# A change to a kernel

A Trainium2 kernel in raw Bass. Each change is traced through the code before it is run; then its result is given, and at the end why.

## The inputs

The reference program's inputs, by name, type and shape:

~~~text
x: float32 [8, 512, 256]
itok_B_0_8: int32 [8]
condB_tauraws: float32 [8]
cond_256: float32 [8, 64]
condB_bn2: float32 [8]
cond_1024: float32 [8, 256]
L0_cond_W1: float32 [10, 256, 64]
L0_cond_b1: float32 [10, 64]
L0_cond_W2: float32 [10, 64, 256]
L0_cond_b2: float32 [10, 256]
L0_cond_gamma: float32 [10, 256]
L0_cond_beta: float32 [10, 256]
L0_ffn_Wg: float32 [8, 256]
L0_ffn_W1: float32 [8, 256, 1024]
L0_ffn_b1: float32 [8, 1024]
L0_ffn_W2: float32 [8, 1024, 256]
L0_ffn_b2: float32 [8, 256]
L1_cond_tau_ctx: float32 []
L1_cond_Wg: float32 [256, 512]
L1_cond_bg: float32 [256]
L1_cond_Wn1: float32 [64, 256]
L1_cond_bn1: float32 [64]
L1_cond_Wsoma: float32 [256, 256]
L1_cond_bsoma: float32 [256]
L1_cond_Wtemp: float32 [256, 256]
L1_cond_btemp: float32 [256]
L1_cond_Wout: float32 [256, 256]
L1_cond_gamma: float32 [256]
L1_cond_beta: float32 [256]
L1_ffn_router_w: float32 [64, 256]
L1_ffn_w_gate: float32 [64, 256, 192]
L1_ffn_w_up: float32 [64, 256, 192]
L1_ffn_w_down: float32 [64, 192, 256]
L1_ffn_ws_gate_up: float32 [256, 384]
L1_ffn_ws_down: float32 [192, 256]
~~~

## The kernel

This version passes the check below. Parts that the changes do not touch are left out, as marked.

~~~python
from contextlib import ExitStack
import concourse.bass as bass
from concourse import mybir
F32 = mybir.dt.float32
F32R = mybir.dt.float32r
BF16 = mybir.dt.bfloat16
I32 = mybir.dt.int32
U32 = mybir.dt.uint32
ALU = mybir.AluOpType
ACT = mybir.ActivationFunctionType
AX = mybir.AxisListType
P = 128
B, S, H = 8, 512, 256
# ... lines 14 to 19 left out
D = 8
HD = D // 2
DRIVES, TRACES = 3, 3
# ... lines 23 to 32 left out
def level(m, per=1):
    return (m + 1 + CREDIT) * per
def wait_moved(eng, sem, m, per):
    if not isinstance(m, int) or m >= 0:
        eng.wait_ge(sem, (m + 1) * per)
def settle(eng, tally):
    eng.sem_inc(tally, 1)
def build(nc, t):
# ... lines 41 to 44 left out
    def sem(name, per=1):
        s = ctx.enter_context(nc.semaphore(name))
        if per:
            credited.append((s, per))
        return s
# ... lines 50 to 53 left out
    m_rows = nc.dram_tensor("m_rows", (2, D * S), F32, kind="Internal").ap()
    odd_rows = nc.dram_tensor("odd_rows", (TOK + P, H), F32, kind="Internal").ap()
    z_rows = nc.dram_tensor("z_rows", (TOK + P, ZW), F32, kind="Internal").ap()
    with ctx:
# ... lines 58 to 63 left out
        before = sb("before", [NT, NT], BF16)
# ... lines 65 to 78 left out
        wn2 = sb("wn2", [HN, D])
# ... lines 80 to 87 left out
        bn2_h = sb("bn2_h", [D, 1])
        gam1 = sb("gam1", [P, CT])
        bet1 = sb("bet1", [P, CT])
        tau = sb("tau", [P, D + 1])
        alpha = sb("alpha", [P, D + 1])
        blend = sb("blend", [P, CT, D])
# ... lines 94 to 158 left out
        h1T, t8, m8 = (wide[0:rows, SLOT + n * S:SLOT + (n + 1) * S] for n, rows in enumerate((HN, D, D)))
# ... lines 160 to 162 left out
        drive, trace = [pair(11.5 + n) for n in range(DRIVES)], [pair(14.5 + n) for n in range(TRACES)]
        acc = [pair(17.5), pair(18.5)]
# ... lines 165 to 198 left out
        xgT = [sb(f"xgT{i}", [P, CT, P]) for i in range(4)]
        HEADS = 4 * SLOT // WW
        FREED = RING - 4
        wring = [area[:, i * WW:(i + 1) * WW] for area, order in (
            (own, range(OWN)), (head, range(HEADS)), (wide, (0, 1, *range(4, 14), 2, 3, 14, 15))) for i in order]
        wex = [w[:, 0:CT * 2 * FF1 + H] for w in wring]
        wdb = [w[:, CT * 2 * FF1 + H:WW] for w in wring]
        sg1 = [sb(f"sg1_{p}", [P, FF1]) for p in range(2)]
        hrow = [sb(f"hrow{p}", [P, FF1]) for p in range(2)]
        hidT = [sb(f"hidT{p}", [P, 2, P]) for p in range(2)]
        ys = [sb(f"ys{i}", [P, H]) for i in range(4)]
        share = [sb(f"share{i}", [P, 1]) for i in range(4)]
        bank = ctx.enter_context(nc.psum_tensor("bank", [P, 8, 512], F32))
        def two(n):
            return bank[:, n:n + 2, :]
        def rows4(n):
            return bank[:, n:n + 2, :].rearrange("p k (j c) -> p (k j) c", c=H)
        decay = bank[:, 7, 0:D + 1]
        def h1_bank(n):
            return 6 if n else 4
        def prep_bank(k):
            return 6 if k == 0 else 1
        def prep_start(k):
            return 4 * k - 8 - (0 if k < 4 else 1 if k == 4 else 2)
        def z_bank(q):
            return 6 if q == B - 1 else 0
        FR = FF1 - P
        LAST = slice(P - FR, P)
        assert FR == P - FR
        loaded0 = sem("loaded0", 0)
        loaded1 = sem("loaded1", 0)
        x1_set = sem("x1_set", 0)
        z_dummy = sem("z_dummy", 0)
        zeros_set = sem("zeros_set", 0)
        ident_set = sem("ident_set", 0)
        consts = sem("consts", 0)
        tally = sem("tally", 0)
        prep1 = sem("prep1", 0)
        prep1a = sem("prep1a", 0)
        N_CONST0 = 2
        a_x = [sem(f"a_x{p}", 16) for p in range(2)]
        a_in = [sem(f"a_in{p}", 16 * 6) for p in range(2)]
        a_stored = [sem(f"a_stored{p}", 16) for p in range(2)]
        a_xTm, a_xT, a_hm, a_h, a_ad, a_y, a_mv, a_rstd, a_nrm, a_nT, a_yT, a_lgm, a_lg = (
            sem("a_" + n) for n in ("xTm", "xT", "hm", "h", "ad", "y", "mv", "rstd", "nrm", "nT", "yT", "lgm", "lg"))
        credits = [len(credited)]
        k_sub, k_exp, k_prob, k_pT, k_sel, k_idx, k_lists, k_rev, k_tab = (
            sem("k_" + n, 0) for n in ("sub", "exp", "prob", "pT", "sel", "idx", "lists", "rev", "tab"))
        b_w1, b_w2 = sem("b_w1", 16), sem("b_w2", 32)
        b_w1h, b_w1l, b_w2h, b_w2l = sem("b_w1h"), sem("b_w1l"), sem("b_w2h"), sem("b_w2l")
        b_hi, b_lo, b_xraw = sem("b_hi"), sem("b_lo"), sem("b_xraw")
        b_got = [sem(f"b_got{p}", 0) for p in range(2)]
        b_put = [sem(f"b_put{p}", 0) for p in range(2)]
        b_take, b_place = sem("b_take"), sem("b_place")
        b_T, b_exT, b_hm, b_h, b_o, b_oa, b_out = (
            sem("b_" + n) for n in ("T", "exT", "hm", "h", "o", "oa", "out"))
        credits.append(len(credited))
        c_m8, c_t8, c_mod, c_gb, c_scan, c_add = (sem("c_" + n) for n in ("m8", "t8", "mod", "gb", "scan", "add"))
# ... lines 257 to 262 stand in the diff
        (c_Tm, c_x1T, c_ctx, c_wgm, c_wgt, c_gat, c_h1m, c_h1, c_som, c_so, c_u,
         c_tem, c_gt, c_pr, c_om, c_mv, c_rs, c_zm, c_zT, c_lgm, c_neg, c_ex, c_top, c_zr,
         c_bm, c_bt, c_hsB, c_am, c_at, c_hsA, c_dm, c_fin) = (
            sem("c_" + n) for n in (
                "Tm", "x1T", "ctx", "wgm", "wgt", "gat", "h1m", "h1", "som", "so", "u",
                "tem", "gt", "pr", "om", "mv", "rs", "zm", "zT", "lgm", "neg", "ex", "top", "zr",
                "bm", "bt", "hsB", "am", "at", "hsA", "dm", "fin"))
        credits.append(len(credited))
        e_w = [sem(f"e_w{i}", 0) for i in range(RING // 2)]
        e_got = [sem(f"e_got{i}", 0) for i in range(ROWS)]
        e_put = [sem(f"e_put{p}", 0) for p in range(2)]
        e_sum = sem("e_sum", 0)
        (e_ms, e_R, e_Rc, e_B, e_S, e_G, e_slot, e_T, e_xT, e_gu, e_sg, e_h, e_hT, e_hc, e_d, e_ys) = (
            sem("e_" + n) for n in ("ms", "R", "Rc", "B", "S", "G", "slot", "T", "xT", "gu", "sg", "h", "hT", "hc", "d", "ys"))
        block = ctx.enter_context(nc.Block())
        def grant(eng, lo, hi):
            for s, per in credited[lo:hi]:
                eng.sem_inc(s, CREDIT * per)
        def ffn(eng, group):
            group(0, False)
            with eng.Fori(1, E0 // 2 - 1) as g:
                group(g, False)
            group(E0 // 2 - 1, True)
        def on(n):
# ... lines 287 to 294 stand in the diff
                step(b)
        @block.sync
        def _(sp):
            def a_load(b):
                h, p = divmod(b, 2)
                sp.wait_ge(a_y, level(b - 2))
                lang = sp.value_load(t["ids"][0:1, b:b + 1], min_val=0, max_val=LANGS - 1)
                sp.dma_start(xt[p][:, :, :], x_rows[b * S:(b + 1) * S, :].rearrange("(t p) c -> p t c", p=P)).then_inc(a_x[p], 16)
                sp.dma_start(w1c[p][:, :, :], t["aW1"].rearrange("l (c p) a -> l p c a", p=P)[bass.ds(lang, 1), :, :, :].rearrange("l p c a -> (l p) c a")).then_inc(a_in[p], 16)
                sp.dma_start(w2c[p][0:AD, :], t["aW2"][bass.ds(lang, 1), :, :].rearrange("l a c -> (l a) c")).then_inc(a_in[p], 16)
                sp.dma_start(w2c[p][AD:AD + 1, :], t["ab2"][bass.ds(lang, 1), :]).then_inc(a_in[p], 16)
                sp.dma_start(b1c[p][:, :], t["ab1"][bass.ds(lang, 1), :].rearrange("l a -> a l")).then_inc(a_in[p], 16)
                sp.dma_start(gam0[:, b, :], t["agam"][bass.ds(lang, 1), :, :].rearrange("l p c -> (l p) c")).then_inc(a_in[p], 16)
                sp.dma_start(bet0[:, b, :], t["abet"][bass.ds(lang, 1), :, :].rearrange("l p c -> (l p) c")).then_inc(a_in[p], 16)
            for b in range(B):
                a_load(b)
            def b_load(g, last):
                for q in range(2):
                    e = 2 * g + q
                    sp.wait_ge(b_w1l, level(e - 1))
                    sp.dma_start(w1s[:, :].rearrange("p (c f) -> p c f", c=CT), t["fW1"].rearrange("e (c p) f -> e p c f", p=P)[bass.ds(e, 1), :, :, :].rearrange("e p c f -> (e p) c f")).then_inc(b_w1, 16)
                    sp.wait_ge(b_w2l, level(e - 1))
                    sp.wait_ge(b_oa, level(2 * (e - 2) + 1))
                    sp.dma_start(w2s[:, :].rearrange("p (f c) -> p f c", c=H), t["fW2"].rearrange("e (f p) c -> e p f c", p=P)[bass.ds(e, 1), :, :, :].rearrange("e p f c -> (e p) f c")).then_inc(b_w2, 16)
                    sp.dma_start(b2r[q][:, :], t["fb2"][bass.ds(e, 1), :].to_broadcast([P, H])).then_inc(b_w2, 16)
            ffn(sp, b_load)
            wait_moved(sp, b_put[0], E0 - 1, 64)
            def c_load(n):
                sp.wait_ge(c_Tm, level(n - 2))
                sp.dma_start(x1t[n % 2], x1_rows[n * S:(n + 1) * S, :].rearrange("(t p) c -> p t c", p=P)).then_inc(c_in[n % 2], 16)
            def e_load(e):
                r = e % RING
                if e >= RING:
                    sp.wait_ge(e_d, level(e - RING))
                sp.dma_start(wex[r], t["mwp"][e, :, :]).then_inc(e_w[r // 2], 16)
                sp.dma_start(wdb[r][LAST, :], t["mwd"][e, :, :]).then_inc(e_w[r // 2], 16)
            def m_load(b, n):
                sp.wait_ge(c_mst, level(b, 16))
                sp.wait_ge(c_u, level(D * (b - 1) + n * HD + HD - 1))
                if b == 0 and n == 1:
                    sp.wait_ge(b_oa, level(2 * E0 - 1))
                sp.dma_start(md[n].rearrange("p d s -> p (d s)"), m_rows[b % 2:b % 2 + 1, n * HD * S:(n + 1) * HD * S].to_broadcast([P, HD * S])).then_inc(c_mdl[n], 16)
            def c_first():
                c_load(0)
                c_load(1)
                m_load(0, 0)
                m_load(0, 1)
            def row_in(q):
                sp.wait_ge(c_fin, level(q - 1))
                sp.dma_start(xr[:, :, :], x1_rows[q * S:(q + 1) * S, :].rearrange("(t p) c -> p t c", p=P)).then_inc(c_xr, 16)
            def z_store(q):
                sp.wait_ge(c_no, level(q, TT))
                sp.wait_ge(c_zr, level(q))
                sp.dma_start(z_rows[q * S:(q + 1) * S, :].rearrange("(t p) c -> p t c", p=P), zrow[:, :, :]).then_inc(c_zst, 16)
            def row_store(q):
                sp.wait_ge(c_fin, level(q))
                sp.dma_start(out[q * S:(q + 1) * S, :].rearrange("(t p) c -> p t c", p=P), ost[:, :, :]).then_inc(c_ost, 16)
            def c_step(b):
                if b > -1 and on(b + 2):
                    c_load(b + 2)
                if b == 1:
                    wait_moved(sp, b_put[1], E0 - 1, 64)
                if b == 3:
                    sp.wait_ge(z_dummy, 16 * 6)
                    for e in range(OWN):
                        e_load(e)
                if b == B - 1:
                    sp.wait_ge(c_som, level(B - 1))
                    sp.wait_ge(c_gat, level(B - 1))
                    for e in range(OWN, OWN + HEADS):
                        e_load(e)
                if on(b - 2):
# ... lines 367 to 373 stand in the diff
                    m_load(b + 1, 0)
                if on(b - 2) and b != B:
                    z_store(b - 2)
                if ahead(b + 1):
                    m_load(b + 1, 1)
                if on(b - 2):
                    row_store(b - 2)
                if b == B:
                    sp.wait_ge(c_om, level(B - 1))
                    for e in range(FREED, RING):
                        e_load(e)
            conditioning(c_first, c_step)
            for e in range(RING, E1):
                e_load(e)
            sp.wait_ge(e_sum, 16)
        @block.gpsimd
        def _(pool):
            G = nc.gpsimd
            G.memset(ident[:, :], 0.0)
            pool.drain()
            G.memset(hT[AD:AD + 1, :], 1.0)
            pool.drain()
            G.affine_select(out=ident[:, :], in_=ident[:, :], compare_op=ALU.not_equal, fill=1.0, base=0,
                            pattern=[[-1, P]], channel_multiplier=1)
            pool.drain().then_inc(ident_set, 1)
            G.memset(ws_db[0:P - FR, :], 0.0)
            pool.drain()
            G.memset(tri[:, :], 1.0)
            pool.drain()
            G.memset(before[:, :], 1.0)
            pool.drain()
            G.memset(mhalf[:, :], -0.5)
            pool.drain()
            G.iota(iota_f[:, :], [[1, P]], base=0, channel_multiplier=0, allow_small_or_imprecise_dtypes=True)
            pool.drain()
            G.iota(iota_p[:, :], [[0, 1]], base=0, channel_multiplier=1, allow_small_or_imprecise_dtypes=True)
            pool.drain()
            G.iota(dummy_row[:, :], [[0, 1]], base=TOK, channel_multiplier=1, allow_small_or_imprecise_dtypes=True)
            pool.drain()
            G.iota(rowbase[:, :], [[0, 1]], base=0, channel_multiplier=S // E0)
            pool.drain()
            G.memset(Rx[:, :, P + 2], 1.0)
            pool.drain()
            G.iota(Rx[:, :, P + 1], [[0, 4]], base=0, channel_multiplier=P, allow_small_or_imprecise_dtypes=True)
            pool.drain()
            G.memset(flip[:, :], 0.0)
            pool.drain()
            G.affine_select(out=flip[:, :], in_=flip[:, :], compare_op=ALU.not_equal, fill=1.0, base=1 - P,
                            pattern=[[1, P]], channel_multiplier=1)
            pool.drain()
            pool.drain()
            G.affine_select(out=tri[:, :], in_=tri[:, :], compare_op=ALU.is_ge, fill=0.0, base=0,
                            pattern=[[1, P]], channel_multiplier=-1)
            pool.drain()
            G.affine_select(out=before[:, :], in_=before[:, :], compare_op=ALU.is_ge, fill=0.0, base=-1,
                            pattern=[[1, NT]], channel_multiplier=-1)
            pool.drain().then_inc(consts, 1)
            grant(pool, credits[2], len(credited))
            def a_pow(b):
# ... lines 433 to 435 left out
                G.tensor_scalar(veps[:, :], mv[p][:, :, 1], EPS, None, ALU.add)
                pool.drain()
                G.tensor_tensor(rstd[p][:, :], veps[:, :], mhalf[:, :], ALU.pow).then_inc(a_rstd, 1)
                pool.drain()
            for b in range(B):
                a_pow(b)
            for first in (True, False):
                src, hi, lo, up, split = ((w1s, w1_hi, w1_lo, b_w1h, b_w1l) if first else
                                          (w2s, w2_hi, w2_lo, b_w2h, b_w2l))
                pool.wait_ge(up, level(3))
                G.tensor_tensor(lo[0][:, :], src[:, :], hi[0][:, :].bitcast(F32), ALU.subtract).then_inc(split, 1)
            pool.wait_ge(k_tab, 1)
            pool.wait_ge(x1_set, 16)
            for p in range(2):
                pool.wait_ge(a_stored[p], level(B // 2 - 1, 16))
            def b_gather(g, r):
                p, e, s = r & 1, 2 * g + (r >> 1), 4 * g + r
                pool.wait_ge(b_T, level(s - 2))
                settle(pool, tally)
                G.tensor_copy(take[p][:, :], idxT[:, 4 * p:4 * p + 4, bass.ds(e, 1)].rearrange("p b e -> p (b e)")).then_inc(b_take, 1)
                pool.wait_ge(b_take, level(s))
                settle(pool, tally)
                for j in range(4):
                    G.indirect_dma_start(xg0[p][:, j, :], None, n0_rows[:, :],
                                         bass.IndirectOffsetOnAxis(ap=take[p][:, j:j + 1], axis=0)).then_inc(b_got[p], 16)
            def b_put_index(g, r):
                p, e, s = r & 1, 2 * g + (r >> 1), 4 * g + r
                pool.wait_ge(b_out, level(s))
                wait_moved(pool, b_put[p], e - 1, 64)
                settle(pool, tally)
                G.tensor_copy(put[p][:, :], idxT[:, 4 * p:4 * p + 4, bass.ds(e, 1)].rearrange("p b e -> p (b e)")).then_inc(b_place, 1)
                pool.wait_ge(b_place, level(s))
                settle(pool, tally)
            def b_put_rows(r, j):
                p = r & 1
                G.indirect_dma_start(x1_rows[:, :], bass.IndirectOffsetOnAxis(ap=put[p][:, j:j + 1], axis=0),
                                     ob[p][:, j, :], None, compute_op=ALU.add).then_inc(b_put[p], 16)
            def b_scatter(g, r):
                b_put_index(g, r)
                for j in range(4):
                    b_put_rows(r, j)
            def rstd_of(q):
                pool.wait_ge(c_mv, level(q))
                pool.wait_ge(c_no, level(q - 1, TT))
                G.tensor_scalar(veps1[:, :], mv1[:, :, 1], 4 * EPS, None, ALU.add)
                G.tensor_scalar(shift1[:, :], mv1[:, :, 0], -1.0, None, ALU.mult)
                pool.drain()
                G.tensor_tensor(rstd1[:, :], veps1[:, :], mhalf[:, :], ALU.pow)
                pool.drain()
                G.tensor_tensor(shift1[:, :], shift1[:, :], rstd1[:, :], ALU.mult).then_inc(c_rs, 1)
            def drive_of(b, d):
                n = D * b + d
                if d % HD == 0:
                    pool.wait_ge(c_mdl[d // HD], level(b, 16))
                pool.wait_ge(c_gb, level(n))
                pool.wait_ge(c_scan, level(n - DRIVES))
                G.tensor_tensor(drive[n % DRIVES], gb[d % 2],
                                md[d // HD][:, d % HD, :].unsqueeze(1).to_broadcast([P, CT, S]), ALU.mult).then_inc(c_u, 1)
# ... lines 494 to 500 stand in the diff
                for r in range(4):
                    if r < 2:
                        b_gather(g, r + 2)
                    elif not last:
                        b_gather(g + 1, r - 2)
                    if not (last and r == 3):
                        b_scatter(g, r)
            b_gather(0, 0)
            b_gather(0, 1)
            ffn(pool, b_group)
            def step(b):
                if on(b - 2):
                    rstd_of(b - 2)
                if on(b - 1):
                    drive_of(b - 1, 7)
                if on(b - 1):
# ... lines 517 to 526 stand in the diff
                    drive_of(b, 2)
                if on(b):
                    add_trace(b, 1)
                if on(b):
                    drive_of(b, 3)
                if on(b):
                    drive_of(b, 4)
# ... lines 534 to 546 stand in the diff
                    for r in range(FREED, RING):
                        o = G.memset(wdb[r][0:P - FR, :], 0.0)
                    o.then_inc(e_pad, 1)
            def front_only():
                drive_of(0, 0)
                b_put_index(E0 // 2 - 1, 3)
                b_put_rows(3, 0)
                drive_of(0, 1)
                b_put_rows(3, 1)
                b_put_rows(3, 2)
                drive_of(0, 2)
                b_put_rows(3, 3)
                G.memset(hsB[0:P - FR, :], 0.0).then_inc(c_pad, 1)
            conditioning(front_only, step)
            pool.wait_ge(z_dummy, 16 * 6)
            pool.wait_ge(c_zst, level(B - 1, 16))
            def e_gather(e):
                i = e % ROWS
                pool.wait_ge(e_slot, level(e // 4))
                pool.wait_ge(e_xT, level(e - ROWS))
                G.indirect_dma_start(xg1[i][:, :], None, z_rows[:, :],
                                     bass.IndirectOffsetOnAxis(ap=slots[:, e:e + 1], axis=0)).then_inc(e_got[i], 16)
            def e_scatter(e):
                pool.wait_ge(e_ys, level(e))
                wait_moved(pool, e_put[e % 2], e // 2 - 1, 16)
                G.indirect_dma_start((out, odd_rows)[e % 2][:, :], bass.IndirectOffsetOnAxis(ap=slots[:, e:e + 1], axis=0),
                                     ys[e % 4][:, :], None, compute_op=ALU.add).then_inc(e_put[e % 2], 16)
            for e in range(ROWS):
                e_gather(e)
            pool.wait_ge(c_ost, level(B - 1, 16))
            ahead_to = ROWS
            for e in range(E1 + 3):
                if e >= 3:
                    e_scatter(e - 3)
                goal = min(E1, e + 1 + ROWS) if e > 3 else 8
                for n in range(ahead_to, goal):
                    e_gather(n)
                ahead_to = goal
            for p in range(2):
                wait_moved(pool, e_put[p], E1 // 2 - 1, 16)
            pool.dma_start(out[0:TOK, :].rearrange("(a r) c -> a (r c)", a=P),
                           odd_rows[0:TOK, :].rearrange("(a r) c -> a (r c)", a=P),
                           accum_op=ALU.add, max_dma_last_dim=8192).then_inc(e_sum, 16)
        @block.scalar
        def _(act):
            A = nc.scalar
            act.dma_start(wg0[:, :, :], t["fWgT"].rearrange("(c p) e -> p c e", p=P)).then_inc(loaded0, 16)
            act.dma_start(b1_0[:, :, :], t["fb1"]).then_inc(loaded0, 16)
            grant(act, credits[0], credits[1])
            def a_xT_out(b):
                act.wait_ge(a_xTm, level(b))
                act.wait_ge(a_hm, level(b - 1))
                A.activation(xT[:, :, :], two(0), ACT.Copy).then_inc(a_xT, 1)
            def a_front(b):
                act.wait_ge(a_hm, level(b))
                act.wait_ge(a_ad, level(b - 1))
                A.activation(hT[0:AD, :], bank[0:AD, 2, :], ACT.Relu, bias=b1c[b % 2][:, :]).then_inc(a_h, 1)
            def a_back(b):
# ... lines 605 to 639 left out
            for dst, src in (
# ... lines 641 to 659 left out
                    (tau[:, 0:D], t["tau"].rearrange("(o d) -> o d", o=1).to_broadcast([P, D])),
                    (tau[:, D:D + 1], t["tau_ctx"].rearrange("(o d) -> o d", o=1).to_broadcast([P, 1])),
# ... lines 662 to 696 left out
            def weighted(b, d):
# ... lines 698 to 700 left out
                act.wait_ge(c_u, level(D * b + d - 2))
# ... lines 702 to 718 left out
            def t8_out(n):
                act.wait_ge(c_m8, level(n))
                A.activation(t8, bank[0:D, h1_bank(n), :], ACT.Tanh, bias=bn2_h[:, :], scale=0.5).then_inc(c_t8, 1)
# ... lines 722 to 726 left out
                act.dma_start(m_rows[n % 2:n % 2 + 1, :].rearrange("o (d s) -> (o d) s", d=D), m8).then_inc(c_mst, 16)
# ... lines 728 to 848 left out
        def _(dve):
# ... lines 850 to 852 left out
            def a_front(b):
                p = b % 2
                dve.wait_ge(a_ad, level(b))
                V.tensor_tensor(y[p][:, :, :], rows4(3), xt[p][:, :, :], ALU.add).then_inc(a_y, 1)
# ... lines 857 to 875 left out
            def row_bases():
# ... lines 877 to 881 left out
                V.tensor_scalar(rowbase_f[B * E0:P, :], rowbase_f[B * E0:P, :], float(S // 2 - B * S), None, ALU.add)
# ... lines 883 to 899 left out
            V.tensor_reduce(red0[:, :], lgf, AX.X, ALU.add)
# ... lines 901 to 919 left out
            V.tensor_scalar(gidx_f[:, :], gidx_f[:, :], rowbase_f[:, :], None, ALU.add)
# ... lines 921 to 933 left out
            V.tensor_tensor(idxT[:, :, :].rearrange("p b e -> p (b e)"), idx_f[:, :], idx2, ALU.add)
# ... lines 935 to 944 left out
            def b_exT_out(s, p):
                dve.wait_ge(b_T, level(s))
                for j in range(4):
                    for c in range(CT):
                        b = 4 * p + j
                        o = V.tensor_scalar(ex_raw[:, c, j * P:(j + 1) * P], bank[:, c, j * P:(j + 1) * P],
                                            gam0[:, b, c:c + 1], bet0[:, b, c:c + 1], ALU.mult, ALU.add)
                o.then_inc(b_xraw, 1)
                dve.drain()
                dve.wait_ge(b_hm, level(8 * (s - 2) + 7))
                V.tensor_copy(ex_hi[p][:, :, :], ex_raw[:, :, :])
                dve.drain()
                V.tensor_tensor(ex_lo[p][:, :, :], ex_raw[:, :, :], ex_hi[p][:, :, :].bitcast(F32),
                                ALU.subtract).then_inc(b_exT, 1)
            def b_o_out(g, r):
                p, q, e, s = r & 1, r >> 1, 2 * g + (r >> 1), 4 * g + r
                dve.wait_ge(b_o, level(s))
                wait_moved(dve, b_put[p], e - 1, 64)
                V.tensor_tensor(ob[p][:, :, :], rows4(6), b2r[q][:, :].unsqueeze(1).to_broadcast([P, 4, H]),
                                ALU.add).then_inc(b_oa, 1)
                dve.drain()
                V.tensor_tensor(ob[p][:, :, :], ob[p][:, :, :],
                                gateT[:, 4 * p:4 * p + 4, bass.ds(e, 1)].to_broadcast([P, 4, H]),
                                ALU.mult).then_inc(b_out, 1)
            def b_group(g, last):
                for r in range(4):
                    p, q, s = r & 1, r >> 1, 4 * g + r
                    if r or not isinstance(g, int) or g:
                        b_o_out(*((g, r - 1) if r else (g - 1, 3)))
                    for f in range(FT0):
                        dve.wait_ge(b_hi, level(8 * s + f))
                        V.tensor_tensor(h1_lo[:, f, :], h1_raw[f % 4][:, :], h1_hi[:, f, :].bitcast(F32),
                                        ALU.subtract).then_inc(b_lo, 1)
                    if not (last and r == 3):
                        b_exT_out(4 * g + r + 1, (r + 1) & 1)
                    if not (last and q == 1):
                        for n in range(4):
                            w_lo(2 * g + q + 1, 1 - q, p == 0, n)
            b_exT_out(0, 0)
            ffn(dve, b_group)
            dve.wait_ge(loaded1, 16 * N_LOADED1)
            V.tensor_scalar(bg_h[:, :], bg_h[:, :], 0.5, None, ALU.mult)
            V.tensor_scalar(btemp_h[:, :], btemp_h[:, :], 0.5, None, ALU.mult)
            V.tensor_scalar(bn2_h[:, :], bn2_h[:, :], 0.5, None, ALU.mult)
            V.tensor_reduce(blend_m[:, :], blend[:, :, :], AX.X, ALU.max)
            dve.drain()
            V.tensor_tensor(blend[:, :, :], blend[:, :, :], blend_m[:, :].unsqueeze(2).to_broadcast([P, CT, D]), ALU.subtract)
            dve.drain().then_inc(prep1a, 1)
            dve.wait_ge(prep1, 1)
            V.tensor_scalar(alpha[:, :], alpha[:, :], 1.0, None, ALU.add)
            V.tensor_reduce(blend_s[:, :], blend[:, :, :], AX.X, ALU.add)
            dve.drain()
            V.reciprocal(alpha[:, :], alpha[:, :])
            V.reciprocal(blend_s[:, :], blend_s[:, :])
            dve.drain()
            V.tensor_scalar(blend_s[:, :], blend_s[:, :], 0.25, None, ALU.mult)
            dve.drain()
            V.tensor_tensor(blend[:, :, :], blend[:, :, :], blend_s[:, :].unsqueeze(2).to_broadcast([P, CT, D]), ALU.mult)
            dve.drain().then_inc(prep1a, 1)
            def scan_unit(b, d):
                dve.wait_ge(c_u, level(D * b + d))
                if d == 0:
                    dve.wait_ge(c_tem, level(b - 2))
# ... lines 1008 to 1014 stand in the diff
                                             drive[(D * b + d) % DRIVES][:, c, :], 0.0, ALU.mult, ALU.add)
                o.then_inc(c_scan, 1)
# ... lines 1017 to 1023 stand in the diff
                dve.wait_ge(c_x1T, level(n))
                dve.wait_ge(c_wgm, level(n - 1))
                for c in range(CT):
                    o = V.tensor_tensor_scan(ctxT[:, c, :], held[:, D:D + 1].to_broadcast([P, S]), x1T[:, c, :],
                                             0.0, ALU.mult, ALU.add)
                o.then_inc(c_ctx, 1)
            def gate_in(n):
                dve.wait_ge(c_wgt, level(n))
                dve.wait_ge(c_gb, level(D * (n - 2) + D - 1))
                V.scalar_tensor_tensor(gated2[n % 2], two(2), 1.0, x1T, ALU.add,
                                       ALU.mult).then_inc(c_gat, 1)
            def gate_soma(q):
                dve.wait_ge(c_gt, level(q))
                dve.wait_ge(c_so, level(q))
                dve.wait_ge(c_om, level(q - 1))
                V.scalar_tensor_tensor(prodT[:, :, :], two(4), 1.0, soma[q % 2][:, :, :], ALU.add,
                                       ALU.mult).then_inc(c_pr, 1)
            def stats(q):
                dve.wait_ge(c_om, level(q))
                dve.wait_ge(c_rs, level(q - 1))
                for j in range(TT):
                    V.bn_stats(stat1[:, j, :], rows4(0)[:, j, :])
                dve.drain()
                for j in range(TT):
                    V.bn_aggr(mv1[:, j, :], stat1[:, j, :])
                dve.drain().then_inc(c_mv, 1)
            lgp = bank[:, 0, 0:TT * E1].rearrange("p (t e) -> p t e", e=E1)
            def to_exponents():
                V.tensor_tensor(neg[:, :, :], lgp, top8[:, :, 0:1].to_broadcast([P, TT, E1]), ALU.subtract).then_inc(c_neg, 1)
            def pick(q):
                dve.wait_ge(c_lgm, level(q))
                settle(dve, tally)
                for j in range(TT):
                    V.max(top8[:, j, :], lgp[:, j, :])
                dve.drain()
                dve.wait_ge(c_ex, level(q - 1))
                if q < B - 1:
                    to_exponents()
                for j in range(TT):
                    V.match_replace(rep[:, j, :], top8[:, j, :], lgp[:, j, :], -3.0e38)
                dve.drain()
                V.tensor_tensor(mask[:, :, :], rep[:, :, :], lgp, ALU.not_equal).then_inc(c_top, 1)
                dve.drain()
                V.tensor_copy(mask_all[:, :, q * TT:(q + 1) * TT].rearrange("p e t -> p t e"), mask[:, :, :])
                if q == B - 1:
                    dve.drain()
                    prep(0, 0)
                    to_exponents()
            def shared_b(q):
                dve.wait_ge(c_bt, level(q))
                dve.wait_ge(c_dm, level(q - 1))
                V.scalar_tensor_tensor(hsB[LAST, :], sgB[:, :], 1.0, bank[0:FR, 2, :], ALU.add, ALU.mult)
                dve.drain()
                V.tensor_tensor(hsB[LAST, :], hsB[LAST, :], bank[LAST, 2, :], ALU.mult).then_inc(c_hsB, 1)
            def shared_a(q):
                dve.wait_ge(c_at, level(q))
                V.scalar_tensor_tensor(hsA[:, :], sgA[:, :], 1.0, bank[:, 2, :], ALU.add, ALU.mult)
                dve.drain()
                V.tensor_tensor(hsA[:, :], hsA[:, :], bank[:, 3, :], ALU.mult).then_inc(c_hsA, 1)
            def route_weights(q):
# ... lines 1084 to 1087 left out
                V.tensor_reduce(wsum[:, :], mask[:, :, :], AX.X, ALU.add)
# ... lines 1089 to 1093 left out
            def finish(q):
# ... lines 1095 to 1097 left out
                V.scalar_tensor_tensor(ost[:, :, :], rows4(4), 0.5, xr[:, :, :], ALU.mult, ALU.add).then_inc(c_fin, 1)
            def prep(k, part):
# ... lines 1100 to 1102 left out
                elif part == 1:
# ... lines 1104 to 1106 left out
                elif part == 2:
# ... lines 1108 to 1110 left out
                    V.tensor_tensor(Bn[:, :], Bf[:, :], Rx[:, :, P - 1], ALU.add)
# ... lines 1112 to 1118 left out
                else:
# ... lines 1120 to 1123 left out
                    V.tensor_scalar(cb[:, :], meta[:, :, 0], -1.0, iota_p[:, :], ALU.mult, ALU.add)
# ... lines 1125 to 1127 left out
                    V.tensor_reduce(pos[:, :], cmp[:, :, 0:P - 1], AX.X, ALU.add)
                    dve.drain()
                    V.scalar_tensor_tensor(slot_f[:, :], pos[:, :], dummy_row[:, :], meta[:, :, 1], ALU.subtract, ALU.add)
# ... lines 1131 to 1133 left out
                    V.tensor_scalar(slots[:, bass.ds(4 * k, 4)], slot_g[:, :], dummy_row[:, :], None, ALU.add).then_inc(e_slot, 1)
            def drain_share():
                add_trace(B - 1, 6)
                add_trace(B - 1, 7)
# ... lines 1138 to 1156 left out
            def step(b):
# ... lines 1158 to 1188 left out
                if on(b):
                    add_trace(b, 4)
# ... lines 1191 to 1209 left out
            def xgT_out(e):
# ... lines 1211 to 1214 left out
                for c in range(CT):
                    o = V.tensor_scalar(xgT[i][:, c, :], bank[:, 3 * (e % 2), c * P:(c + 1) * P],
                                        gam1[:, c:c + 1], bet1[:, c:c + 1], ALU.mult, ALU.add)
# ... lines 1218 to 1243 left out
        def _(pe):
# ... lines 1245 to 1313 left out
                wait_moved(pe, b_got[p], m, 64)
                pe.wait_ge(b_xraw, level(s - 1))
                for j in range(4):
                    for c in range(CT):
                        o = T.transpose(bank[:, c, j * P:(j + 1) * P], xg0[p][:, j, c * P:(c + 1) * P], ident[:, :])
                o.then_inc(b_T, 1)
            def b_group(g, last):
                for r in range(4):
                    p, q, s, e = r & 1, r >> 1, 4 * g + r, 2 * g + (r >> 1)
                    if p == 0:
                        pe.wait_ge(b_w1l, level(e))
                    pe.wait_ge(b_exT, level(s))
                    for f in range(FT0):
                        pe.wait_ge(b_h, level(8 * s + f - 4))
                        for c in range(CT):
                            at = slice(c * FF0 + f * P, c * FF0 + (f + 1) * P)
                            for n, (w, x) in enumerate(((w1_hi, ex_hi), (w1_hi, ex_lo), (w1_lo, ex_hi))):
                                o = T.matmul(bank[:, 2 + f % 4, :], w[q][:, at], x[p][:, c, :],
                                             start=(c == 0 and n == 0), stop=(c == CT - 1 and n == 2))
                        o.then_inc(b_hm, 1)
                    if not (last and r == 3):
                        b_T_in(s + 1, 1 - p, 2 * g + (r + 1) // 2)
                    if p == 0:
                        pe.wait_ge(b_w2l, level(e))
                    pe.wait_ge(b_oa, level(s - 1))
                    for j in range(4):
                        rows = slice(j * P, (j + 1) * P)
                        for f in range(FT0):
                            if j == 0:
                                pe.wait_ge(b_lo, level(8 * s + f))
                            for n, (x, w) in enumerate(((h1_hi, w2_hi), (h1_hi, w2_lo), (h1_lo, w2_hi))):
                                o = T.matmul(rows4(6)[:, j, :], x[:, f, rows], w[q][:, f * H:(f + 1) * H],
                                             start=(f == 0 and n == 0), stop=(f == FT0 - 1 and n == 2))
                        if j == TT - 1:
                            o.then_inc(b_o, 1)
                        if last and r == 3:
                            row_0(j)
            def project(o_banks, w, src):
                for n in range(CT):
                    k = len(src)
                    for c in range(k):
                        o = T.matmul(bank[:, o_banks + n, :], w[:, c, n * P:(n + 1) * P], src[c], start=(c == 0),
                                     stop=(c == k - 1))
                return o
            def x1T_in(n):
                pe.wait_ge(c_in[n % 2], level(n // 2, 16))
                pe.wait_ge(c_fin, level(n - 4))
                if n == 1:
                    pe.wait_ge(c_t8, level(0))
                pe.wait_ge(c_pr, level(n - 3))
                for c in range(CT):
                    for j in range(TT):
                        o = T.transpose(bank[:, 4 + c, j * P:(j + 1) * P], x1t[n % 2][:, j, c * P:(c + 1) * P], ident[:, :])
                o.then_inc(c_Tm, 1)
            def h1_in(n):
                pe.wait_ge(c_x1T, level(n))
                pe.wait_ge(c_t8, level(n - 1))
                for c in range(CT):
# ... lines 1372 to 1378 stand in the diff
                project(4, wtemp, [acc[q % 2][:, 0, :], acc[q % 2][:, 1, :]]).then_inc(c_tem, 1)
            def t8_in(n):
                pe.wait_ge(c_h1, level(n))
                T.matmul(bank[0:D, h1_bank(n), :], wn2[:, :], h1T, start=True, stop=True).then_inc(c_m8, 1)
            def wg_in(n):
                pe.wait_ge(c_ctx, level(n))
                pe.wait_ge(c_hsA, level(n - 3))
                project(2, wg1, [x1T[:, 0, :], x1T[:, 1, :], ctxT[:, 0, :], ctxT[:, 1, :]]).then_inc(c_wgm, 1)
            def soma_in(n):
                pe.wait_ge(c_gat, level(n))
                project(2, wsoma, [x1T[:, 0, :], x1T[:, 1, :]]).then_inc(c_som, 1)
            def out_in(q):
                pe.wait_ge(c_pr, level(q))
                pe.wait_ge(c_top, level(q - 1))
                for j in range(TT):
                    for c in range(CT):
                        o = T.matmul(rows4(0)[:, j, :], prodT[:, c, j * P:(j + 1) * P], wout[:, c, :],
                                     start=(c == 0), stop=(c == CT - 1))
                o.then_inc(c_om, 1)
            def z_in(q):
                for j in range(TT):
                    pe.wait_ge(c_no, level(q - 1, TT) + (j + 1 if z_bank(q) else TT))
                    for c in range(CT):
                        o = T.transpose(bank[:, z_bank(q) + c, j * P:(j + 1) * P], zrow[:, j, c * P:(c + 1) * P], ident[:, :])
                o.then_inc(c_zm, 1)
            def logits_in(q):
                pe.wait_ge(c_zT, level(q))
                for j in range(TT):
                    for c in range(CT):
                        o = T.matmul(bank[:, 0, j * E1:(j + 1) * E1], zT[:, c, j * P:(j + 1) * P], router[:, c, :],
                                     start=(c == 0), stop=(c == CT - 1))
                o.then_inc(c_lgm, 1)
            def shared_b_in(q):
                pe.wait_ge(c_zT, level(q))
                if q + 2 < B:
                    pe.wait_ge(c_so, level(q + 2))
                pe.wait_ge(c_hsA, level(q - 1))
                for c in range(CT):
                    o = T.matmul(bank[:, 2, :], ws_gu[:, c, P:2 * P], zT[:, c, :], start=(c == 0),
                                 stop=(c == CT - 1))
                o.then_inc(c_bm, 1)
            def shared_a_in(q, half=None):
                if half != 1:
                    pe.wait_ge(c_hsB, level(q))
                for n, lo in ((0, 0), (1, 2 * P)):
                    if half in (None, n):
                        for c in range(CT):
                            o = T.matmul(bank[:, 2 + n, :], ws_gu[:, c, lo:lo + P], zT[:, c, :], start=(c == 0),
                                         stop=(c == CT - 1))
                if half != 0:
                    o.then_inc(c_am, 1)
            def down_in(q):
                pe.wait_ge(c_hsA, level(q))
                if q + 1 < B:
                    pe.wait_ge(c_pr, level(q + 1))
                if q == 0:
                    pe.wait_ge(c_pad, 1)
# ... lines 1436 to 1440 left out
            def prep(k, part):
# ... lines 1442 to 1447 left out
                elif part == 1:
# ... lines 1449 to 1506 left out
            def row_0(j):
                if j == 0:
                    x1T_in(0)
                elif j == 1:
                    h1_in(0)
                    pe.wait_ge(prep1a, 2)
                elif j == 2:
# ... lines 1514 to 1584 left out
def kernel(**inputs):
# ... lines 1586 to 1594 left out
    for short, name, layout in LAYOUT:
# ... lines 1596 to 1598 left out
        elif layout == "columns":
            a = a.reshape(*a.shape[:-1], -1, P).swapaxes(-1, -2)
        elif layout == "partition first":
# ... lines 1602 to 1611 left out
~~~

## The check

Each version is built for the chip and then run in the instruction-level simulator with its race detector on. The run must end, and the outputs must be finite and agree with the reference within bounds. A version can fail by a data race, a semaphore race, a deadlock, NaN or inf, wrong values, a read of memory that it has not written, or a refusal by the build. The simulator fills memory that was never written with NaN and refuses most reads of bytes that still belong to an earlier tile.

## Change 1, to the kernel above

~~~diff
--- before.py
+++ after.py
@@ -257,6 +257,7 @@
         c_no = sem("c_no", TT)
         c_mst = sem("c_mst", 16)
         c_mdl = [sem(f"c_mdl{n}", 16) for n in range(2)]
+        c_acc = [sem(f"c_acc{p}", 0) for p in range(2)]
         c_pad, e_pad = sem("c_pad", 0), sem("e_pad", 0)
         c_in = [sem(f"c_in{p}", 16) for p in range(2)]
         c_xr, c_zst, c_ost = sem("c_xr", 16), sem("c_zst", 16), sem("c_ost", 16)
@@ -287,8 +288,14 @@
             return 0 <= n < B
         def ahead(n):
             return 0 < n < B
-        def added(b, d):
-            return level((D - 1) * b + d - 1)
+        BY_DMA = (1, 2, 3, 5, 6, 7)
+        def wait_added(eng, b, d):
+            if b == B - 1:
+                eng.wait_ge(c_add, level(B - 1 + d - 1))
+            elif b >= 0 and d in BY_DMA:
+                eng.wait_ge(c_acc[b % 2], 16 * (len(BY_DMA) * (b // 2) + BY_DMA.index(d) + 1))
+            elif b >= 0:
+                eng.wait_ge(c_add, level(b))
         def conditioning(first, step):
             first()
             for b in range(-1, B + 2):
@@ -367,7 +374,7 @@
                     row_in(b - 2)
                 if b == B:
                     z_store(B - 2)
-                    sp.wait_ge(c_add, added(B - 1, D - 1))
+                    wait_added(sp, B - 1, D - 1)
                     for e in range(OWN + HEADS, FREED):
                         e_load(e)
                 if ahead(b + 1):
@@ -494,7 +501,11 @@
             def add_trace(b, d):
                 pool.wait_ge(c_scan, level(D * b + d))
                 if d > 1:
-                    pool.wait_ge(c_add, added(b, d - 1))
+                    wait_added(pool, b, d - 1)
+                if b < B - 1:
+                    pool.dma_start(acc[b % 2].rearrange("p c s -> p (c s)"), trace[((D - 1) * b + d - 1) % TRACES].rearrange("p c s -> p (c s)"),
+                                   accum_op=ALU.add).then_inc(c_acc[b % 2], 16)
+                    return
                 pool.drain()
                 G.tensor_tensor(acc[b % 2][:, :, :], acc[b % 2][:, :, :], trace[((D - 1) * b + d - 1) % TRACES], ALU.add).then_inc(c_add, 1)
             def b_group(g, last):
@@ -517,10 +528,10 @@
                     add_trace(b - 1, 5)
                 if ahead(b):
                     drive_of(b, 0)
+                if on(b - 1) and b != B:
+                    add_trace(b - 1, 6)
                 if ahead(b):
                     drive_of(b, 1)
-                if on(b - 1) and b != B:
-                    add_trace(b - 1, 6)
                 if on(b - 1) and b != B:
                     add_trace(b - 1, 7)
                 if ahead(b):
@@ -534,13 +545,13 @@
                 if on(b):
                     add_trace(b, 2)
                 if on(b):
+                    drive_of(b, 5)
+                if on(b):
                     add_trace(b, 3)
-                if on(b):
-                    drive_of(b, 5)
                 if on(b):
                     drive_of(b, 6)
                 if b == B:
-                    pool.wait_ge(c_add, added(B - 1, D - 1))
+                    wait_added(pool, B - 1, D - 1)
                     for r in range(FREED):
                         G.memset(wdb[r][0:P - FR, :], 0.0)
                     pool.wait_ge(c_om, level(B - 1))
@@ -1008,7 +1019,7 @@
                     dst = acc[b % 2]
                 else:
                     n = (D - 1) * b + d - 1
-                    dve.wait_ge(c_add, level(n - TRACES))
+                    wait_added(dve, (n - TRACES) // (D - 1), (n - TRACES) % (D - 1) + 1)
                     dst = trace[n % TRACES]
                 for c in range(CT):
                     o = V.tensor_tensor_scan(dst[:, c, :], decay[:, d:d + 1].to_broadcast([P, S]),
@@ -1017,7 +1028,7 @@
             def add_trace(b, d):
                 dve.wait_ge(c_scan, level(D * b + d))
                 if d > 1:
-                    dve.wait_ge(c_add, added(b, d - 1))
+                    wait_added(dve, b, d - 1)
                 dve.drain()
                 V.tensor_tensor(acc[b % 2][:, :, :], acc[b % 2][:, :, :], trace[((D - 1) * b + d - 1) % TRACES], ALU.add).then_inc(c_add, 1)
             def ctx_scan(n, held=decay):
@@ -1372,7 +1383,7 @@
                     o = T.matmul(bank[0:HN, h1_bank(n), :], wn1[:, c, :], x1T[:, c, :], start=(c == 0), stop=(c == CT - 1))
                 o.then_inc(c_h1m, 1)
             def temp_in(q):
-                pe.wait_ge(c_add, added(q, D - 1))
+                wait_added(pe, q, D - 1)
                 if q + 2 < B:
                     pe.wait_ge(c_x1T, level(q + 2))
                 pe.wait_ge(c_fin, level(q - 2))
~~~

### Trace

1. Hunks in order.
- New semaphores `c_acc[0..1]`, created with `per` 0.
- `added` gives way to `BY_DMA` and `wait_added`.
- The sync engine's wait before `e_load(OWN + HEADS..)` is rewritten.
- Pool's `add_trace` becomes an accumulating DMA from `trace` into `acc` for b < B-1.
- Pool's `add_trace(b-1, 6)` moves ahead of `drive_of(b, 1)`.
- Pool's `add_trace(b, 3)` moves behind `drive_of(b, 5)`, and the memset wait is rewritten.
- `scan_unit`, the Vector engine's `add_trace` and `temp_in` use `wait_added`.

2. Credits. `sem(name, per)` appends to `credited` only `if per:`. Thus `c_acc` receives no grant and starts at 0, and its thresholds contain no CREDIT: `16 * (6 * (b // 2) + index + 1)`. `c_add` keeps its credit and is waited through `level`. The two styles agree with their creations.

3. `c_add` counts. For b = 0..6 only d = 4 increments it, on the Vector engine. After batch b the count above credit is b+1, which is `level(b)`. Batch 7 increments it for d = 1..7: after d the count is 7+d, and `level(B - 1 + d - 1)` is 7+d plus credit. At d = 1 that is 8, and at d = 7 it is 14. Both match.

Can Pool's first batch-7 increment arrive before the Vector increment for (6,4), and so meet a wait wrongly? Pool issues `add_trace(6, 5)` earlier in its stream, and that executes `wait_added(pool, 6, 4)`, a wait for 7. The increment to 8 follows it.

4. `c_acc` counts. Batch 0 on parity 0 gives 16, 32, 48 for d = 1, 2, 3 and 64, 80, 96 for d = 5, 6, 7. Batch 2 begins at 112. Batch 5 on parity 1 ends at 16*(12+6) = 288, batch 6 at 384. These equal the DMAs issued on that parity, including none for batch 7.

5. Can two DMAs sharing one `c_acc` be in flight? The Trainium skill's DMA page warns that a partial count from a later DMA can fill in for an earlier one. Within a batch, d = 2 waits for d = 1 and d = 3 for d = 2. The Vector add of d = 4 waits for 48 through `wait_added(dve, b, 3)`, and Pool's d = 5 waits for `c_add` of d = 4. Then 6 waits for 5 and 7 for 6. Across batches b and b+2, Pool's d = 1 waits `c_scan` of (b+2, 1). That follows scan (b+2, 0), which waits `c_tem, level(b)`, and `temp_in(b)` waits for all six DMAs. The chain is closed, so each threshold has one possible set of increments.

6. Accumulate against other access to `acc`. That page also warns that an accumulating DMA holds nothing between its read and its write. The first DMA of batch b needs scan 0, which wrote `acc` whole; `c_scan` of (b,1) covers both. The Vector add at d = 4 sits between completed DMA 3 and unissued DMA 5. The PE read waits for 16*(6*(b//2)+6), and the next overwrite waits for `c_tem`. No pair is left open.

7. Trace slot reuse. `scan_unit` uses n = 7b+d-1 and needs n-3 consumed.
- n = 0, 1, 2 gives a quotient of -1; neither branch is taken, so no wait, and the slot is fresh.
- n = 3 (batch 0, d = 4) gives (0,1), a wait for 16.
- n = 6 gives (0,4), `c_add` level(0).
- n = 7 (batch 1, d = 1) gives n-3 = 4, so (0,5), a wait for 64.
- n = 49 (batch 7, d = 1) gives 46, so (6,5): 16*(18+4) = 352.
- n = 51 gives 48, so (6,7): 384.
- n = 52 gives 49, so (7,1): `c_add` 8.

The DMA source is thus read fully before each rewrite, since the count comes from that very DMA's completion. Pool program order is no longer relied on.

8. Pool visibility. Removing `pool.drain()` on the DMA branch loses nothing for these operands: `trace` comes from the Vector engine and is covered by the `c_scan` wait, while the previous add is covered by `c_acc` or `c_add`. In batch 7 the drain and the `tensor_tensor` remain. Its `acc[1]` was last touched by DMA in batch 5, ordered by `c_tem` of 5 before scan (7,0).

9. Operand legality. The DMA is issued from Pool, where the skill allows accumulation. Source and destination are both SBUF with dim 0 as partitions. Does `"p c s -> p (c s)"` hold for a pair? The body of `pair` is left out; positions such as 17.5 and 18.5 stand one unit apart, and `WW`-sized pieces share the area. The flattened row is CT*S = 1024 elements, 4 KiB, if the pair is contiguous. Both sides use the same construction. The dtype appears to be fp32 on both sides, with no cast visible. No destination element repeats.

10. Reuse of the wide area at the end. Sync waits for `c_add` 14 before loading the expert weights. The Vector engine performs `add_trace(7, 7)` after scan (7,3), which waited for 384, so every DMA of batch 6 lies behind that count. Batch 5's DMAs lie behind `temp_in(5)` and scan (7,0). Pool's memset into `wdb[r]` takes the same wait.

11. Deadlock from the moved calls. `add_trace(b-1, 6)` ahead of `drive_of(b, 1)` needs scan (b-1,6) and DMA 5. Scan (b-1,6) needs drive (b-1,6), issued in the earlier step, and slot n-3 = (b-1,3), also issued. DMA 5 needs the Vector's d = 4 add, which needs DMA 3, issued in step b-1. None of these direct edges reaches drive (b,1).

`drive_of(b, 5)` ahead of `add_trace(b, 3)` needs `c_gb` of 8b+5 and `c_scan` of 8b+2. The gate buffer needs `c_u` of 8b+3, and drive 3 is earlier. Scan (b,2) needs slot (b-1,6), i.e. its DMA, issued before. So direct edges contain no cycle. Could the scalar engine's work before `weighted(b, 5)` wait on a Vector instruction behind `add_trace(b, 4)`? Those streams are left out, so this remains the one unresolved order.

12. First and last trips. In step 0, Pool's (0,1) DMA waits only for scan. In step B, `on(b-1)` runs `add_trace(7, 5)` on Pool with `c_add` 11, given by the Vector's d = 4. `add_trace(7, 6)` and 7 are in `drain_share`, waiting for 12 and 13. Each is supplied.

13. Weighing. The riskiest new access is the accumulating DMA into `acc` beside the Vector's d = 4 add and PE's read. It is closed by `eng.wait_ge(c_acc[b % 2], 16 * (len(BY_DMA) * (b // 2) + BY_DMA.index(d) + 1))` in one direction and by `eng.wait_ge(c_add, level(b))` in the other. What is left is a possible cycle through unseen scalar and Vector order, and the unseen layout of `pair`. The forecast is that the version passes.

Verdict before the run: it passes the check (chance of passing: 82 in 100).

### Result

The version passed the check. It also gave the right result on a Trainium2 chip.

## Why change 1 passed

A near version failed with a semaphore race:

~~~text
SemaphoreRace: PE (I-10089) waits for semaphore $170 c_acc >= 96, which can be met by Pool (I-1327) (incremented it to 64), Pool (I-1334) (incremented it to 80), Pool (I-1340) (incremented it to 96) and also by Pool (I-1327) (incremented it to 64), Pool (I-1334) (incremented it to 80), Pool (I-1345) (incremented it to 112): on hardware the wait may pass after either.
~~~

From that version to this one:

~~~diff
--- before.py
+++ after.py
@@ -258,5 +258,5 @@
         c_mst = sem("c_mst", 16)
         c_mdl = [sem(f"c_mdl{n}", 16) for n in range(2)]
-        c_acc = sem("c_acc", 0)
+        c_acc = [sem(f"c_acc{p}", 0) for p in range(2)]
         c_pad, e_pad = sem("c_pad", 0), sem("e_pad", 0)
         c_in = [sem(f"c_in{p}", 16) for p in range(2)]
@@ -294,5 +294,5 @@
                 eng.wait_ge(c_add, level(B - 1 + d - 1))
             elif b >= 0 and d in BY_DMA:
-                eng.wait_ge(c_acc, 16 * (len(BY_DMA) * b + BY_DMA.index(d) + 1))
+                eng.wait_ge(c_acc[b % 2], 16 * (len(BY_DMA) * (b // 2) + BY_DMA.index(d) + 1))
             elif b >= 0:
                 eng.wait_ge(c_add, level(b))
@@ -505,5 +505,5 @@
                 if b < B - 1:
                     pool.dma_start(acc[b % 2].rearrange("p c s -> p (c s)"), trace[((D - 1) * b + d - 1) % TRACES].rearrange("p c s -> p (c s)"),
-                                   accum_op=ALU.add).then_inc(c_acc, 16)
+                                   accum_op=ALU.add).then_inc(c_acc[b % 2], 16)
                     return
                 pool.drain()
~~~

The easiest place to break is PE's `wait_added(pe, q, D - 1)` in `temp_in`. For q = 0 it needs 96, the completion of batch 0's six DMAs.

Batch 1's first DMA has no wait on batch 0's last one. In `add_trace` the call to `wait_added` stands under `if d > 1:`, so at d = 1 only `c_scan` is awaited. The scan's slot wait reaches back only to (0, 5), 64. The two DMAs can be in flight together.

In the near version both incremented one `c_acc`. Its message shows that: after 64 and 80, either I-1340 or I-1345 can supply what the wait for 96 needs. Those are likely the DMAs of (0, 7) and (1, 1); the message gives no batch. The message states the race rule. The DMA skill page states it too: two DMAs in flight on one semaphore can fill each other's count.

`.then_inc(c_acc[b % 2], 16)` and the `b // 2` threshold put the two on different semaphores. The next DMA on the same one is (2, 1). It follows scan (2, 0), which waits for `c_tem`, and `temp_in(0)` raises that only after its wait for 96. Within a batch, each DMA after the first waits for the previous addition.

The trace in hindsight. The forecast was right. Step 5 decided it: each parity has one DMA outstanding, through the in-batch waits and the `c_tem` chain from b to b+2. It did not spell out that batches b and b+1 do overlap, which is why the parity split is needed.

Step 10 is false in "Sync waits for `c_add` 14 before loading the expert weights". That wait comes before `range(OWN + HEADS, FREED)` and the loads after it in the stream; `range(OWN)` is loaded at `b == 3` and the `HEADS` group at `b == B - 1`, both before that wait.

Steps 9 and 11 left the `pair` layout and the scalar order open on left-out lines. The simulator run settles that this version has no deadlock or refusal there; the chip run separately gave the right result.

To carry over. When engine additions become DMAs that increment a shared semaphore, check for every threshold whether a later DMA, the next batch's first included, can be in flight before the awaited one completes. If it can, make the later one wait for the awaited one, or give them separate semaphores, with thresholds recounted per semaphore.
